# A change to a kernel

A Trainium2 kernel in raw Bass. Each change is traced through the code before it is run; then its result is given, and at the end why.

## The inputs

The reference program's inputs, by name, type and shape:

~~~text
dense_ctx: float32 [1024, 16]
ids: int32 [1024, 39]
tbl_0: float32 [1000, 16]
tbl_1: float32 [1250, 16]
tbl_2: float32 [1250, 16]
tbl_3: float32 [125000, 16]
tbl_4: float32 [12500, 16]
tbl_5: float32 [1000, 16]
tbl_6: float32 [125000, 16]
tbl_7: float32 [1250, 16]
tbl_8: float32 [125000, 16]
tbl_9: float32 [1000, 16]
tbl_10: float32 [12500, 16]
tbl_11: float32 [12500, 16]
tbl_12: float32 [125000, 16]
tbl_13: float32 [1000, 16]
tbl_14: float32 [125000, 16]
tbl_15: float32 [1250, 16]
tbl_16: float32 [12500, 16]
tbl_17: float32 [1000, 16]
tbl_18: float32 [1250, 16]
tbl_19: float32 [1000, 16]
tbl_20: float32 [1250, 16]
tbl_21: float32 [1000, 16]
tbl_22: float32 [125000, 16]
tbl_23: float32 [125000, 16]
tbl_24: float32 [1250, 16]
tbl_25: float32 [12500, 16]
tbl_26: float32 [1250, 16]
tbl_27: float32 [1000, 16]
tbl_28: float32 [1250, 16]
tbl_29: float32 [1000, 16]
tbl_30: float32 [1000, 16]
tbl_31: float32 [125000, 16]
tbl_32: float32 [1000, 16]
tbl_33: float32 [125000, 16]
tbl_34: float32 [1250, 16]
tbl_35: float32 [125000, 16]
tbl_36: float32 [12500, 16]
tbl_37: float32 [125000, 16]
tbl_38: float32 [1000, 16]
W_top1: float32 [272, 512]
b_top1: float32 [512]
W_top2: float32 [512, 256]
b_top2: float32 [256]
W_top3: float32 [256, 1]
L0_rec_w0: float32 [39, 39, 128]
L0_rec_w1: float32 [39, 64, 128]
L0_rec_w2: float32 [39, 64, 128]
L0_rec_b0: float32 [128]
L0_rec_b1: float32 [128]
L0_rec_b2: float32 [128]
~~~

## The kernel

This version passes the check below. Parts that the changes do not touch are left out, as marked.

~~~python
from contextlib import ExitStack
import concourse.bass as bass
from concourse import mybir
F32 = mybir.dt.float32
F32R = mybir.dt.float32r
BF16 = mybir.dt.bfloat16
I32 = mybir.dt.int32
ALU = mybir.AluOpType
ACT = mybir.ActivationFunctionType
AX_X = mybir.AxisListType.X
P = 128
FIELDS = 39
DIM = 16
SHIFTS = FIELDS // 2 + 1
SPC = P // FIELDS
ROWS0 = SPC * FIELDS
CHUNKS0 = -(-SHIFTS // SPC)
XROWS = FIELDS + CHUNKS0 * SPC - 1
UNITS = 128
HALF = UNITS // 2
CHUNKS = (FIELDS + 1) // 2
N = 512
DPT = N // P
TPB = DIM // DPT
PAIRS = CHUNKS // 2
PAIRS0 = -(-CHUNKS0 // 2)
KINDS = {1: "UPVPUPVPVP", 0: "UUUU", 2: "UUVUPUVPVP"}
ORDER = (1, 0, 2)
EARLY_OUT = (0, 2, 3) + (4,) * PAIRS
SPLITS = {layer: len(kinds) - kinds.count("U") for layer, kinds in KINDS.items()}
PE_ORDER = {1: (0, 1, 2, 3, 4, 5, 6, 7, 8, 9), 2: (0, 1, 2, 3, 4, 5, 6, 7, 8, 9)}
WHOLE_SLOTS = 6
SPLIT_SLOTS = 4
GATHERS_AFTER = {1: (0, 1, 0, 0, 8), 2: (2, 2, 2)}
GATHERS_EARLY = (20, 10, 9)
GATHERS_OF_TILE = (10, 10, 11, 8)
D2_AFTER = 6
XT_AFTER = 3
X1_AFTER = 2
TRANSPOSES_AFTER = 1
TILES_IN_PART_01 = 3
TILES_IN_PART_2 = 2
DEFER = 2
LOADS = 5
CPL = CHUNKS // LOADS
TWICE = 2
EMB_AFTER = 6
D0_AFTER = 4
AHEAD = 2
WARM_UP = 10
SMALL_RUNS = ((0, 3), (17, 22), (26, 31))
SMALL = tuple(f for start, stop in SMALL_RUNS for f in range(start, stop))
TABLE_ROWS = 125
TERMS = 3
IDS_PER_BANK = 4
FIRST_WARM_UP = 24
TABLES_OF_ACT = 4
FILL_UP = 10
GATHER_GROUPS = (12, 12, 8, 7)
class Tile:
    def __init__(self, first, turn=None):
        self.first, self.turn = first, turn
    def plus(self, n):
        return Tile(self.first + n, self.turn)
    def count(self, each, offset=0):
        fixed = each * self.first + offset
        return fixed if self.turn is None else self.turn * (each * TPB) + fixed
    def blocks(self, each=1, offset=0):
        fixed = each * (self.first // TPB) + offset
        return fixed if self.turn is None else self.turn * each + fixed
    def visits(self, ring, each=1, offset=0):
        fixed = each * (self.first // ring) + offset
        return fixed if self.turn is None else self.turn * (each * TPB // ring) + fixed
def wait(eng, semaphore, value):
    if not isinstance(value, int) or value > 0:
        eng.wait_ge(semaphore, value)
def build_kernel(nc, dense_ctx, ids, tables, W_top1, b_top1, W_top2, b_top2, W_top3,
                 w0, w1, w2, b0, b1, b2, y):
    B = ids.shape[0]
    BLOCKS = B // P
    TILES = BLOCKS * TPB
    CTX = dense_ctx.shape[1]
# ... lines 83 to 86 left out
    TURNS = (TILES - 2 * AHEAD) // TPB
    WEIGHT_LOADS = 12
    assert all(kinds[-1] != "U" for layer, kinds in KINDS.items() if layer)
    x_rows = nc.dram_tensor("x_rows", (TILES, XROWS, N), F32, kind="Internal").ap()
    w0_k = nc.dram_tensor("w0_k", (FIELDS, XROWS, UNITS), F32, kind="Internal").ap()
    w0_h = nc.dram_tensor("w0_h", (XROWS, FIELDS, UNITS), F32, kind="Internal").ap()
    with ExitStack() as ctx:
        def sb(name, shape, dt=F32):
            return ctx.enter_context(nc.sbuf_tensor(name, shape, dt))
        def bank(name):
            return ctx.enter_context(nc.psum_tensor(name, [P, N], F32))
        def sem(name):
            return ctx.enter_context(nc.semaphore(name))
        ident = sb("ident", [P, P])
# ... lines 101 to 105 left out
        def runs(places):
            found = []
            for n, (layer, c) in enumerate(places):
                if c == CHUNKS - 1:
                    continue
                if found and (layer, c) == (found[-1][1], found[-1][2] + found[-1][3]):
                    found[-1][3] += 1
                else:
                    found.append([n, layer, c, 1])
            return found
        w_whole = sb("w_whole", [P, len(whole_chunks), UNITS])
        w_head = sb("w_head", [P, len(split_chunks), UNITS], F32R)
        w_rest = sb("w_rest", [P, len(split_chunks), UNITS], F32R)
        bias = sb("bias", [P, 3])
        bias_t1 = sb("bias_t1", [P, M1])
        bias_t2 = sb("bias_t2", [P, M2])
        wt3 = sb("wt3", [P, M2])
        ctx_rows = sb("ctx_rows", [P, BLOCKS, CTX])
        idx_next = sb("idx_next", [P, FIELDS], I32)
        idx = sb("idx", [P, FIELDS], I32)
        gathered = sb("gathered", [P, FIELDS, DIM])
        emb = sb("emb", [P, SPC, FIELDS * DIM])
        xt_and_ctx = sb("xt_and_ctx", [HALF + CTX, 2, N])
        xt = xt_and_ctx[0:FIELDS]
        ctx_t = xt_and_ctx[HALF:HALF + CTX].rearrange("p a n -> p (a n)")
        x_shift = sb("x_shift", [P, CHUNKS0, N])
        ring = x_shift[0:FIELDS, 3, 0:XROWS]
        selector = x_shift[0:FIELDS, 1:3, :].rearrange("p c n -> p (c n)")[:, 0:CHUNKS0 * ROWS0]
        selector = selector.rearrange("p (c q) -> p c q", q=ROWS0)
        x_rep = sb("x_rep", [P, LOADS + TWICE, CPL, N])
        whole = sb("whole", [P, WHOLE_SLOTS, 2, N])
        head = sb("head", [P, SPLIT_SLOTS, 2, N], F32R)
        rest = sb("rest", [P, SPLIT_SLOTS, 2, N], F32R)
        w0a, w0b = (whole[:, slot].rearrange("p a n -> p (a n)")[:, 0:CHUNKS0 * UNITS]
                    .rearrange("p (c s) -> p c s", s=UNITS) for slot in range(2))
# ... lines 141 to 147 left out
        at = [0]
        def in_x_rep(rows, size, first=0):
            at[0] += size
            return flat[first:first + rows, at[0] - size:at[0]]
# ... lines 152 to 176 left out
        x0_bank = [bank("x0_even"), bank("x0_odd")]
        x12_banks = ctx.enter_context(nc.psum_tensor("x12_banks", [P, 2, N], F32))
        x1_bank, x2_bank = x12_banks[:, 0, :], x12_banks[:, 1, :]
        whole_psum = ctx.enter_context(nc.psum_tensor("whole_psum", [P, 2, N], F32))
# ... lines 181 to 205 left out
        s_ident0 = sem("ident_zeroed")
        s_ident = sem("ident_ready")
        s_ring = sem("ring_ready")
        s_first = sem("first_rows_copied")
        s_select = sem("first_shift_selected")
        s_ids0 = sem("first_ids_loaded")
        s_ids = sem("next_ids_loaded")
        s_idx = sem("idx_ready")
        s_gather = [sem(f"gather_landed_{g}") for g in range(len(GATHER_GROUPS))]
        s_emb = sem("emb_ready")
        s_x0 = sem("x0_transposed")
        s_xt = sem("xt_ready")
        s_stored = sem("x_rows_stored")
        s_shift = sem("x_shift_loaded")
        s_rep = [sem(f"x_rep_loaded_{g}") for g in range(LOADS + TWICE)]
        s_prod = sem("products_made")
        s_head = sem("heads_made")
        s_rest_p = sem("rests_made_by_pool")
        s_rest_v = sem("rests_made_by_vector")
        s_used = sem("products_used")
        s_split_h = sem("weight_heads_made")
        s_split = sem("weights_split")
        s_wt = sem("top_weights_loaded")
        s_zero = sem("ctx_terms_zeroed")
        s_wheads = sem("ctx_weight_heads_made")
# ... lines 231 to 245 left out
        s_out = sem("y_stored")
        def before(t, layer, j, kinds="UPV"):
            def among(which, upto=None):
                return sum(kind in kinds for kind in KINDS[which][:upto])
            here = among(layer, j)
            if t.turn is None and t.first < 0:
                return here
            last = t.turn is None and t.first == TILES - 1
            for which in ORDER[:ORDER.index(layer)]:
                if not (which == 0 and last):
                    here += among(which)
            return t.count(sum(among(which) for which in ORDER), among(0) + here)
        def number(t, layer, j, kinds):
            return before(Tile(t.first), layer, j, kinds)
        def rep_place(t, g):
            return g + LOADS if g < TWICE and t.first % 2 else g
        def wait_rep(eng, t, g):
            loads = 48 if g == LOADS - 1 else 32
            eng.wait_ge(s_rep[rep_place(t, g)], t.visits(2, loads, loads) if g < TWICE else t.count(loads, loads))
# ... lines 265 to 267 left out
        def earlier(t, layer, j, kinds, back):
            now = run_order.index((t.first, layer, j))
            found = [x for x in run_order[:now] if KINDS[x[1]][x[2]] in kinds]
            if len(found) < back:
                return None
            step, layer, j = found[-back]
            return Tile(step, t.turn), layer, j
        def kind_of(product):
            return KINDS[product[1]][product[2]]
        def wait_used(eng, product):
            t, layer, j = product
            place = j if layer == 0 else PE_ORDER[layer].index(j)
            eng.wait_ge(s_used, before(t, layer, 0) + place + 1)
        def wait_rest(eng, product):
            kind = kind_of(product)
            eng.wait_ge(s_rest_p if kind == "P" else s_rest_v, before(*product, kind) + 1)
        def split_slot(product):
            return number(*product, "PV") % SPLIT_SLOTS
        in_period = TPB * sum(kind in "UP" for kinds in KINDS.values() for kind in kinds)
        def ring_place(product):
            return number(*product, "UP") % in_period % WHOLE_SLOTS
        place_of = {(step, layer, j): ring_place((Tile(step), layer, j)) for step, layer, j in run_order
                    if KINDS[layer][j] in "UP"}
        def before_in_place(t, layer, j):
            now = run_order.index((t.first, layer, j))
            found = [x for x in run_order[:now] if place_of.get(x) == place_of[t.first, layer, j]]
            if not found:
                return None
            step, layer, j = found[-1]
            return Tile(step, t.turn), layer, j
        def whole_slot(product):
            return whole[:, ring_place(product)]
        def stage(t, layer):
            if t.turn is None and t.first < 0:
                return 0
            last = t.turn is None and t.first == TILES - 1
            return t.count(3, {1: 1, 0: 2, 2: 3}[layer] - (1 if last and layer == 2 else 0))
        def z_of(t, layer):
            return z[stage(Tile(t.first), layer) % 2]
        group_of = [g for g, size in enumerate(GATHER_GROUPS) for _ in range(size)]
        def wait_gathers(eng, t, groups):
            for g in groups:
                first = GATHER_GROUPS[g] - sum(group_of[f] == g for f in SMALL)
                eng.wait_ge(s_gather[g], t.blocks(16 * GATHER_GROUPS[g], 16 * first))
        def repeated(g):
            return CPL - (g == LOADS - 1)
        def by_two(g):
            return [[0, HALF], [2 * N, repeated(g)], [1, N]]
        def source(row, first, pattern):
            return bass.AP(tensor=row.tensor, offset=row.offset + first * N, ap=pattern)
        def steps(eng, body, turns=TURNS):
            for t in range(-AHEAD, LOOP0):
                body(Tile(t))
            with eng.Fori(0, turns) as turn:
                for k in range(TPB):
                    body(Tile(LOOP0 + k, turn))
            for t in range(LOOP0 + turns * TPB, TILES):
                body(Tile(t))
        def has_layers12(t):
            return t.turn is not None or t.first >= 0
        def has_layer0(t):
            return t.turn is not None or -1 <= t.first < TILES - 1
        def has_transposes(t):
            return t.turn is not None or t.first < TILES - AHEAD
        mlp_jobs = [(1, 0, m) for m in range(M1)] + [(2, 0, m) for m in range(M2)]
        mlp_jobs += [(1, 1, m) for m in range(M1)] + [(2, 1, m) for m in range(M2)] + [(3, 1, 0)]
        mlp_jobs.insert(M1 + M2 + 2, (3, 0, 0))
        assert B == 2 * N
        early_jobs = M1
        def mlp_bank(n):
            return mlp[2 + n % 2] if n < early_jobs else mlp[n % len(mlp)]
        small_groups = []
        for start, stop in SMALL_RUNS:
            for f in range(start, stop):
                i = SMALL.index(f)
# ... lines 343 to 345 left out
        def load_tables(eng, which):
            for i in which:
                eng.dma_start(small_table[:, before_small[i]:before_small[i + 1], :],
                              tables[SMALL[i]].rearrange("(p c) d -> p c d", p=TABLE_ROWS)).then_inc(s_table, 16)
        def is_first(t):
            return t.turn is None and t.first == 0
        def is_last(t):
            return t.turn is None and t.first == TILES - 1
        block = ctx.enter_context(nc.Block())
        @block.sync
        def _(sp):
# ... lines 357 to 359 left out
            def load_indices(t):
                copied = t.plus(1).blocks(1, 1)
                if t.first % TPB == TPB - 1 and (t.turn is not None or copied + 1 < BLOCKS):
                    sp.wait_ge(s_idx, copied)
                    rows = by_block[copied + 1] if t.turn is None else by_block[bass.ds(copied + 1, 1)]
                    sp.dma_start(idx_next[:], rows).then_inc(s_ids, 16)
            sp.dma_start(w0_k[:, 0:FIELDS, :], w0).then_inc(s_w0_ext, 16)
            sp.dma_start(w0_k[:, FIELDS:, :], w0[:, 0:XROWS - FIELDS, :]).then_inc(s_w0_ext, 16)
            sp.dma_start(w0_h[0:FIELDS, :, :], w0).then_inc(s_w0_ext, 16)
            sp.dma_start(w0_h[FIELDS:, :, :], w0[0:XROWS - FIELDS, :, :]).then_inc(s_w0_ext, 16)
            load_tables(sp, range(TABLES_OF_ACT, len(SMALL)))
            sp.dma_start(ctx_rows[:], dense_ctx.rearrange("(b p) c -> p b c", p=P)).then_inc(s_ctx_rows, 16)
# ... lines 372 to 387 left out
            for layer, w in ((1, w1), (2, w2)):
                rows = w.rearrange("h k s -> (h k) s")
                sp.dma_start(w_loaded[layer][:, 0:CHUNKS - 1, :],
                             rows[0:whole_rows].rearrange("(c p) s -> p c s", p=P)).then_inc(s_w, 16)
                for half in range(2):
                    sp.dma_start(w_loaded[layer][half * HALF:(half + 1) * HALF, CHUNKS - 1, :],
                                 rows[whole_rows:]).then_inc(s_w, 16)
            for n, b in enumerate((b0, b1, b2)):
                sp.dma_start(bias[:, n:n + 1], b.rearrange("(s a) -> s a", a=1)).then_inc(s_w, 16)
# ... lines 397 to 400 left out
            sp.dma_start(wt3[:], W_top3.rearrange("(c p) a -> p (c a)", p=P),
                         allow_slow_non_contiguous=True).then_inc(s_w, 16)
            def load_rep(t, groups):
                nxt = t.plus(1)
                row = x_rows[nxt.count(1)] if nxt.turn is None else x_rows[bass.ds(nxt.count(1), 1)]
                for g in groups:
                    user = t.plus(-1) if g < TWICE else t
                    if user.turn is not None or user.first >= 0:
                        sp.wait_ge(s_prod, before(user, 2, (g + 1) * (CPL // 2)))
                    elif t.first == 0 and g == 0:
                        sp.wait_ge(s_split, 1)
                    place = rep_place(nxt, g)
                    sp.dma_start(x_rep[0:HALF, place, 0:repeated(g)],
                                 source(row, 2 * CPL * g, by_two(g))).then_inc(s_rep[place], 16)
                    if g == LOADS - 1:
                        sp.dma_start(x_rep[:, place, CPL - 1, :],
                                     source(row, FIELDS - 1, [[0, P], [1, N]])).then_inc(s_rep[place], 16)
            def body(t):
                first = has_layer0(t) and not has_layers12(t)
                if has_layer0(t) and not first:
                    load_rep(t, range(TWICE))
                load_indices(t)
                if has_transposes(t):
                    nxt = t.plus(AHEAD)
                    row = x_rows[nxt.count(1)] if nxt.turn is None else x_rows[bass.ds(nxt.count(1), 1)]
                    wait(sp, s_xt, nxt.count(1, 1))
                    now = xt[:, nxt.first % 2, :]
                    sp.dma_start(source(row, 0, [[N, FIELDS], [1, N]]), now).then_inc(s_stored, 16)
                    if not first and has_layer0(t):
                        sp.wait_ge(s_prod, before(t, 0, PAIRS0))
                    sp.dma_start(source(row, FIELDS, [[N, XROWS - FIELDS], [1, N]]),
                                 now[0:XROWS - FIELDS, :]).then_inc(s_stored, 16)
                    if first:
                        load_rep(t, range(LOADS))
                        sp.wait_ge(s_prod, before(t, 0, PAIRS0))
                    wait(sp, s_stored, nxt.count(32, 32))
                    for r in range(SPC if has_layer0(t) else 0):
                        src = source(row, r, [[N, FIELDS], [SPC * N, CHUNKS0], [1, N]])
                        sp.dma_start(x_shift[FIELDS * r:FIELDS * (r + 1), :, :], src).then_inc(s_shift, 16)
                if has_layer0(t) and not first:
                    load_rep(t, range(TWICE, LOADS))
            steps(sp, body, TURNS - 2)
            sp.wait_ge(s_prod, before(Tile(TILES - 2), 2, PAIRS))
            sp.dma_start(wt1, W_top1[0:2 * P].rearrange("(c p) m -> p c m", p=P)).then_inc(s_wt, 16)
            sp.dma_start(wt1c, W_top1[2 * P:]).then_inc(s_wt, 16)
            sp.dma_start(wt2, W_top2.rearrange("(c p) m -> p c m", p=P)).then_inc(s_wt, 16)
            sp.wait_ge(s_w0_load, 16 * 2 * SPC)
            sp.wait_ge(s_out, 16)
        @block.gpsimd
        def _(pool):
            def copy_indices():
                nc.gpsimd.tensor_copy(idx[:], idx_next[:]).then_inc(s_idx, 1)
            def gather(f):
                nc.gpsimd.indirect_dma_start(
                    gathered[:, f, :], None, tables[f],
                    bass.IndirectOffsetOnAxis(ap=idx[:, f:f + 1], axis=0)).then_inc(s_gather[group_of[f]], 16)
            def rests(t, layer, fields, refill=None):
                split = [j for j, kind in enumerate(KINDS[layer]) if kind == "P"]
                for n, j in enumerate(split):
                    product = t, layer, j
                    if refill is not None and j == split[-2]:
                        pool.wait_ge(s_emb, refill)
                        pool.wait_ge(s_ids, refill * 16)
                    if refill is not None and j == split[-1]:
                        pool.wait_ge(s_idx, refill)
                    pool.wait_ge(s_head, before(t, layer, j, "PV") + 1)
                    nc.gpsimd.tensor_tensor(rest[:, split_slot(product)], whole_slot(product),
                                            head[:, split_slot(product)].bitcast(F32),
# ... lines 469 to 479 left out
            nc.gpsimd.affine_select(out=ident[:], in_=ident[:], compare_op=ALU.not_equal, fill=1.0,
                                    base=0, pattern=[[-1, P]], channel_multiplier=1).then_inc(s_ident, 1)
            for each in row_kinds:
                at = sum(row_kinds[:row_kinds.index(each)])
# ... lines 484 to 497 left out
            def body(t):
                if not has_layers12(t):
                    return
                ahead = t.plus(AHEAD)
                k = ahead.first % TPB
                refill = None
                if t.turn is None and t.first < LOOP0:
                    fields = early[:GATHERS_EARLY[1 + t.first]]
                    del early[:GATHERS_EARLY[1 + t.first]]
                elif t.turn is None and ahead.blocks(1, 1) >= BLOCKS:
                    fields = []
                else:
                    first = sum(GATHERS_OF_TILE[:k])
                    fields = list(range(first, first + GATHERS_OF_TILE[k]))
                    if k == 0:
                        refill = ahead.blocks(1, 1)
                rests(t, 1, fields, refill)
                rests(t, 2, fields)
            steps(pool, body, TURNS - 1)
        @block.scalar
        def _(act):
            load_tables(act, range(TABLES_OF_ACT))
            act.wait_ge(s_ctx_t, 1)
            for half in range(B // N):
                nc.scalar.copy(ctx_t[:, half * N:(half + 1) * N], mlp[half][0:CTX, :]).then_inc(s_ctx, 1)
            act.wait_ge(s_table, 16 * len(SMALL))
            nc.scalar.copy(table_terms[:, :, 0, :], small_table).then_inc(s_high, 1)
            act.wait_ge(s_left, 1)
            nc.scalar.copy(table_terms[:, :, 1, :], small_left).then_inc(s_mid, 1)
            act.wait_ge(s_w, 16 * WEIGHT_LOADS)
            for layer in (1, 2):
                n = split_chunks.index((layer, CHUNKS - 1))
# ... lines 530 to 532 left out
            for n, layer, c, count in runs(split_chunks):
                mm = nc.scalar.copy(w_head[:, n:n + count, :], w_loaded[layer][:, c:c + count, :])
            mm.then_inc(s_split_h, 1)
            def relu(out, z_rows, b):
                return nc.scalar.activation(out, z_rows, ACT.Relu, bias=b)
            def relu_by_sample(direct, t, z_rows, b):
                d = t.first % TPB * DPT
                return relu(direct[:, :, d:d + DPT].rearrange("p b d -> p d b"),
                            z_rows.rearrange("p (d b) -> p d b", d=DPT), b)
            def mlp_out(n):
                layer, half, m = mlp_jobs[n]
                full = mlp_bank(n)
                act.wait_ge(s_mm, n + 1)
                if layer == 1:
                    relu(h1[half][:, m, :], full, bias_t1[:, m:m + 1]).then_inc(s_act, 1)
                elif layer == 2:
                    relu(h2[:, m, half * N:(half + 1) * N], full, bias_t2[:, m:m + 1]).then_inc(s_act, 1)
                else:
                    nc.scalar.copy(y_row[:, half * N:(half + 1) * N], full[0:1, :]).then_inc(s_act, 1)
            def load_odd_rows(t, groups):
                nxt = t.plus(1)
                row = x_rows[nxt.count(1)] if nxt.turn is None else x_rows[bass.ds(nxt.count(1), 1)]
                act.wait_ge(s_stored, nxt.count(32, 32))
                for g in groups:
                    user = t.plus(-1) if g < TWICE else t
                    if user.turn is not None or user.first >= 0:
                        act.wait_ge(s_prod, before(user, 2, (g + 1) * (CPL // 2)))
                    place = rep_place(nxt, g)
                    act.dma_start(x_rep[HALF:P, place, 0:repeated(g)],
                                  source(row, 2 * CPL * g + 1, by_two(g))).then_inc(s_rep[place], 16)
            def heads(t, layer, upto=None, start=0, loads={}):
                split = [j for j, kind in enumerate(KINDS[layer]) if kind != "U"]
                for j in split[start:upto]:
                    product = t, layer, j
                    act.wait_ge(s_prod, before(t, layer, j) + 1)
                    last = earlier(t, layer, j, "PV", SPLIT_SLOTS)
                    if last is not None:
                        wait_used(act, last)
                    src = whole_slot(product) if kind_of(product) == "P" else whole_psum[:]
                    nc.scalar.copy(head[:, split_slot(product)], src).then_inc(s_head, 1)
                    if j in loads:
                        load_odd_rows(t, loads[j])
            def out_layer2(t):
                act.wait_ge(s_used, before(t, 2, PAIRS))
                if t.first % TPB == 0:
                    wait(act, s_part2, t.blocks())
                elif t.first % TPB == TILES_IN_PART_2:
                    wait(act, s_sum2, t.blocks())
                relu_by_sample(direct2, t, z_of(t, 2)[:], bias[:, 2:3]).then_inc(s_d2, 1)
            def spread(t):
                wait_gathers(act, t, range(len(GATHER_GROUPS)))
                if is_first(t):
                    act.wait_ge(s_small, len(small_groups))
                wait(act, s_x0, t.count(1))
                nc.scalar.copy(emb[:], gathered[:].rearrange("p f d -> p (f d)").unsqueeze(1)
                               .to_broadcast([P, SPC, FIELDS * DIM])).then_inc(s_emb, 1)
            def next_block_starts(t):
                first = t.plus(AHEAD + 1)
                return first.first % TPB == 0 and (first.turn is not None or first.first < TILES)
            def transposed(t):
                nxt = t.plus(AHEAD)
                act.wait_ge(s_x0, nxt.count(1, 1))
                wait(act, s_stored, nxt.count(32, -32))
                nc.scalar.copy(xt[:, nxt.first % 2, :],
                               x0_bank[nxt.first % 2][0:FIELDS, :]).then_inc(s_xt, 1)
            def wait_direct01(t):
                if t.first % TPB == 0:
                    wait(act, s_part01, t.blocks())
                elif t.first % TPB == TILES_IN_PART_01:
                    wait(act, s_sum01, t.blocks())
            def out_layer1(t):
                zz = z_of(t, 1)
                act.wait_ge(s_used, before(t, 1, PAIRS))
                relu(x2_bank[0:HALF, :], zz[0:HALF, :], bias[0:HALF, 1:2]).then_inc(s_x2, 1)
                relu(x2_bank[HALF:P, :], zz[0:HALF, :], bias[0:HALF, 1:2]).then_inc(s_x2, 1)
                wait_direct01(t)
                relu_by_sample(direct01[HALF:P], t, zz[HALF:P, :], bias[HALF:P, 1:2]).then_inc(s_d01, 1)
            def next_x1(t):
                zz = z_of(t, 0)
                act.wait_ge(s_used, before(t, 0, PAIRS0))
                relu(x1_bank[0:HALF, :], zz[0:HALF, :], bias[0:HALF, 0:1]).then_inc(s_x1, 1)
                relu(x1_bank[HALF:P, :], zz[0:HALF, :], bias[0:HALF, 0:1]).then_inc(s_x1, 1)
            def next_direct(t):
                nxt = t.plus(1)
                wait_direct01(nxt)
                relu_by_sample(direct01[0:HALF], nxt, z_of(t, 0)[HALF:P, :], bias[HALF:P, 0:1]).then_inc(s_d01, 1)
            def body(t):
                if not has_layers12(t):
                    if not has_layer0(t):
                        spread(Tile(0))
                    if has_transposes(t):
                        transposed(t)
                    if not has_layer0(t):
                        nc.scalar.copy(x_shift[0:ROWS0, 0, :], x0_bank[0][0:ROWS0, :]).then_inc(s_first, 1)
                    else:
                        load_odd_rows(t, range(LOADS))
                        next_x1(t)
                        next_direct(t)
                    return
                for n in range(SPLITS[1] + 1):
                    if n == D2_AFTER and (t.turn is not None or t.first > 0):
                        out_layer2(t.plus(-1))
                    if n == XT_AFTER and has_transposes(t):
                        transposed(t)
                    heads(t, 1, start=n, upto=n + 1, loads={1: [0], 2: [1]} if has_layer0(t) else {})
                out_layer1(t)
                for n in range(SPLITS[2] + 1):
                    if n == X1_AFTER and has_layer0(t):
                        next_x1(t)
                    if n == EMB_AFTER and next_block_starts(t):
                        spread(t.plus(AHEAD + 1))
                    if n == D0_AFTER and has_layer0(t):
                        next_direct(t)
                    if is_last(t):
                        for job in range(EARLY_OUT[n], EARLY_OUT[n + 1]):
                            mlp_out(job)
                    heads(t, 2, start=n, upto=n + 1, loads={6: [2], 7: [3], 9: [4]} if has_layer0(t) else {})
            steps(act, body, TURNS - 1)
            out_layer2(Tile(TILES - 1))
            for n in range(early_jobs, len(mlp_jobs)):
                mlp_out(n)
            act.wait_ge(s_act, len(mlp_jobs))
            act.dma_start(y.rearrange("b a -> a b"), y_row).then_inc(s_out, 16)
            act.wait_ge(s_out, 16)
        @block.vector
        def _(dve):
            nc.vector.memset(ident[:], 0.0).then_inc(s_ident0, 1)
            for w in (w0a, w0b):
                nc.vector.memset(w, 0.0).then_inc(s_w0_zero, 1)
            dve.wait_ge(s_ids0, 16)
            nc.vector.tensor_copy(ids_f, idx[:]).then_inc(s_ids_f, 1)
            dve.wait_ge(s_row_ids, len(row_kinds))
            for i, each in enumerate(rows_of):
                at = sum(row_kinds[:row_kinds.index(each)])
                dve.wait_ge(s_ids_bank, min(i // IDS_PER_BANK * IDS_PER_BANK + IDS_PER_BANK, len(SMALL)))
                nc.vector.tensor_tensor(
                    onehots[:, before_small[i]:before_small[i + 1], :],
# ... lines 670 to 675 left out
            dve.wait_ge(s_ident, 1)
            nc.vector.tensor_copy(ring[:, 0:FIELDS], ident[0:FIELDS, 0:FIELDS]).then_inc(s_ring, 1)
            nc.vector.tensor_copy(ring[:, FIELDS:XROWS], ident[0:FIELDS, 0:XROWS - FIELDS]).then_inc(s_ring, 1)
            dve.wait_ge(s_ring, 2)
            windows = bass.AP(tensor=ring[:].tensor, offset=ring[:].offset,
# ... lines 681 to 690 left out
            def split_ctx(half):
                now = ctx_t[:, half * N:(half + 1) * N]
                dve.wait_ge(s_ctx, 2)
                if half:
                    dve.wait_ge(s_mm, M1)
                for rows in (low, high):
                    nc.vector.tensor_copy(ctx_terms[rows, :], now).then_inc(s_cheads, 1)
                dve.wait_ge(s_cheads, 2 * (half + 1))
                nc.vector.tensor_tensor(ctx_terms[middle, :], now, ctx_terms[high, :].bitcast(F32),
                                        ALU.subtract).then_inc(s_crest, 1)
# ... lines 701 to 724 left out
            def product(t, layer, j, xk, x0, rows):
                now = t, layer, j
                if kind_of(now) == "V":
                    out = whole_psum
                    last = earlier(t, layer, j, "V", 1)
                    if last is not None:
                        wait_rest(dve, last)
                else:
                    out = whole_slot(now)
                    last = before_in_place(t, layer, j)
                    if last is not None and kind_of(last) == "U":
                        wait_used(dve, last)
                    elif last is not None:
                        wait_rest(dve, last)
                width = x0.shape[1]
                nc.vector.tensor_tensor(out[0:rows, 0:width, :],
                                        xk[0:rows, :].unsqueeze(1).to_broadcast([rows, width, N]),
                                        x0, ALU.mult).then_inc(s_prod, 1)
            def split_top_weights():
                dve.wait_ge(s_wt, 48)
                dve.wait_ge(s_zero, 2)
                for rows in (low, middle, high):
                    nc.vector.tensor_copy(wt1c_terms[rows, :], wt1c).then_inc(s_wheads, 1)
                dve.wait_ge(s_wheads, 3)
                nc.vector.tensor_tensor(wt1c_terms[high, :], wt1c, wt1c_terms[high, :].bitcast(F32),
                                        ALU.subtract).then_inc(s_wrest, 1)
            def rest_of(product):
                dve.wait_ge(s_head, before(*product, "PV") + 1)
                nc.vector.tensor_tensor(rest[:, split_slot(product)], whole_psum[:],
                                        head[:, split_slot(product)].bitcast(F32),
                                        ALU.subtract).then_inc(s_rest_v, 1)
            def layer12(t, layer, xk):
                later = []
                for j in range(PAIRS):
                    if layer == 1 and (2 * j) % CPL == 0:
                        wait_rep(dve, t, 2 * j // CPL)
                    c = 2 * j % CPL
                    product(t, layer, j, xk, x_rep[:, rep_place(t, 2 * j // CPL), c:c + 2, :], P)
                    if KINDS[layer][j] == "V":
                        later.append(j)
                    while later and (later[0] <= j - DEFER or j == PAIRS - 1 or
                                     KINDS[layer][j + 1] == "V"):
                        rest_of((t, layer, later.pop(0)))
            def add_tiles(direct, tiles, done):
                nc.vector.tensor_reduce(direct[:, :, DIM], direct[:, :, 0:tiles * DPT], AX_X, ALU.add).then_inc(done, 1)
            def add_rest(out, direct, tiles, t, part, done):
                b = t.blocks()
                cols = out[:, b * P:(b + 1) * P] if t.turn is None else out[:, bass.ds(b * P, P)]
                dve.wait_ge(part, t.blocks(1, 1))
                nc.vector.tensor_reduce(cols, direct[:, :, tiles * DPT:], AX_X, ALU.add).then_inc(done, 1)
            def add_rest_of_block(t):
                dve.wait_ge(s_d01, t.count(2, 2))
                add_rest(sum01, direct01, TILES_IN_PART_01, t, s_part01, s_sum01)
                dve.wait_ge(s_d2, t.count(1, 1))
                add_rest(sum2, direct2, TILES_IN_PART_2, t, s_part2, s_sum2)
            def add_in_gap(t):
                last = t.plus(-1)
                if t.first % TPB == 0 and (t.turn is not None or t.first > 0):
                    add_rest_of_block(last)
                if t.first % TPB == TILES_IN_PART_2:
                    dve.wait_ge(s_d2, last.count(1, 1))
                    add_tiles(direct2, TILES_IN_PART_2, s_part2)
                if t.first % TPB == TILES_IN_PART_01:
                    dve.wait_ge(s_d01, last.count(2, 2))
                    add_tiles(direct01, TILES_IN_PART_01, s_part01)
            def body(t):
                if has_layers12(t):
                    dve.wait_ge(s_x1, t.count(2, 2))
                    layer12(t, 1, x1_bank)
                if has_layer0(t):
                    nxt = t.plus(1)
                    dve.wait_ge(s_xt, nxt.count(1, 1))
                    wait(dve, s_shift, nxt.count(16 * SPC))
                    for j in range(PAIRS0):
                        c = slice(2 * j, min(2 * j + 2, CHUNKS0))
                        if has_layers12(t):
                            product(t, 0, j, x0_bank[nxt.first % 2], x_shift[0:ROWS0, c, :], ROWS0)
                        else:
                            dve.wait_ge(s_first, 1)
                            dve.wait_ge(s_select, j + 1)
                            product(t, 0, j, x_shift[0:ROWS0, 0, :],
                                    first_shift[j][0:ROWS0, 0:c.stop - c.start, :], ROWS0)
                if is_last(t):
                    split_top_weights()
                if has_layers12(t):
                    add_in_gap(t)
                    dve.wait_ge(s_x2, t.count(2, 2))
                    layer12(t, 2, x2_bank)
            steps(dve, body)
# ... lines 814 to 816 left out
        def _(pe):
# ... lines 818 to 823 left out
            for b in range(BLOCKS):
                mm = nc.tensor.transpose(mlp[b * P // N][0:CTX, b * P % N:b * P % N + P],
                                         ctx_rows[:, b, :], ident[:])
            mm.then_inc(s_ctx_t, 1)
            def keep_busy(count):
                for n in range(count):
                    nc.tensor.matmul(z[1][:], onehots[:, n % 4, :],
                                     onehots[:, 0:N // P, :].rearrange("p c b -> p (c b)"), start=True, stop=True)
            pe.wait_ge(s_onehot, len(SMALL))
            keep_busy(FIRST_WARM_UP)
            pe.wait_ge(s_low, 1)
            for i in range(len(SMALL)):
                for c in range(before_small[i], before_small[i + 1]):
                    mm = nc.tensor.matmul(small_sums[i], onehots[:, c, :],
                                          table_terms[:, c, :, :].rearrange("p s d -> p (s d)"),
                                          start=(c == before_small[i]), stop=(c == before_small[i + 1] - 1))
                mm.then_inc(s_summed, 1)
            pe.wait_ge(s_small, len(small_groups))
            wait_gathers(pe, Tile(0), range(3))
            keep_busy(WARM_UP)
            pe.wait_ge(s_w0, 1)
            def select(j):
                for i in range(2 * j, min(2 * j + 2, CHUNKS0)):
                    mm = nc.tensor.matmul(first_shift[j][0:ROWS0, i - 2 * j, :], selector[:, i, :], xt[:, 0, :],
                                          start=True, stop=True)
                mm.then_inc(s_select, 1)
            def layer12(t, layer, j):
                zz = z_of(t, layer)
                now = t, layer, j
                if kind_of(now) == "U":
                    pe.wait_ge(s_prod, before(*now) + 1)
                    terms = [(w_whole[:, whole_chunks.index((layer, 2 * j + i)), :], whole_slot(now)[:, i, :])
                             for i in range(2)]
                else:
                    wait_rest(pe, now)
                    terms = []
                    for i in range(2):
                        n = split_chunks.index((layer, 2 * j + i))
                        hd, rs = head[:, split_slot(now), i, :], rest[:, split_slot(now), i, :]
                        if 2 * j + i < CHUNKS - 1:
                            terms += [(w_rest[:, n, :], hd), (w_head[:, n, :], hd), (w_head[:, n, :], rs)]
                        else:
                            terms += [(w_head[:, n, :], hd), (w_rest[:, n, :], rs)]
                for i, (w, x) in enumerate(terms):
                    mm = nc.tensor.matmul(zz[:], w, x, start=(j == PE_ORDER[layer][0] and i == 0),
                                          stop=(j == PE_ORDER[layer][-1] and i == len(terms) - 1))
                mm.then_inc(s_used, 1)
            def mlp_job(n):
# ... lines 872 to 875 left out
                if layer == 1:
                    terms = [(wt1c_terms[:, units], ctx_terms[:]), (wt1[:, 0, units], sum01[:, cols]),
                             (wt1[:, 1, units], sum2[:, cols])]
                    if m == 0:
                        pe.wait_ge(s_crest, half + 1)
                        pe.wait_ge(s_sum01, TILES // TPB * (half + 1) // (B // N))
                        pe.wait_ge(s_sum2, TILES // TPB * (half + 1) // (B // N))
                elif layer == 2:
                    terms = [(wt2[:, c, units], h1[half][:, c, :]) for c in range(M1)]
# ... lines 885 to 890 left out
                for i, (w, x) in enumerate(terms):
                    if layer > 1:
                        pe.wait_ge(s_act, mlp_jobs.index((layer - 1, half, i)) + 1)
                    mm = nc.tensor.matmul(out, w, x, start=(i == 0), stop=(i == len(terms) - 1))
                mm.then_inc(s_mm, 1)
            def layer0(t, j):
                pe.wait_ge(s_prod, before(t, 0, j) + 1)
                for i in range(2 * j, min(2 * j + 2, CHUNKS0)):
                    mm = nc.tensor.matmul(z_of(t, 0)[:], w0s[0:ROWS0, i, :],
                                          whole_slot((t, 0, j))[0:ROWS0, i - 2 * j, :],
                                          start=(i == 0), stop=(i == CHUNKS0 - 1))
                mm.then_inc(s_used, 1)
            def body(t):
                if has_layers12(t):
                    wait(pe, s_d01, t.count(2, 1))
                    for j in PE_ORDER[1][:TRANSPOSES_AFTER]:
                        layer12(t, 1, j)
                if has_transposes(t):
                    nxt = t.plus(AHEAD)
                    if nxt.first % TPB == 0:
                        wait(pe, s_emb, nxt.blocks(1, 1))
                    if has_layers12(t):
                        pe.wait_ge(s_prod, before(t.plus(-1), 0, PAIRS0))
                    out = x0_bank[nxt.first % 2]
                    for i in range(DPT):
                        d = nxt.first % TPB * DPT + i
                        rows = emb[:].rearrange("p r (f d) -> p (r f) d", d=DIM)[:, :, d]
                        mm = nc.tensor.transpose(out[0:ROWS0, i * P:(i + 1) * P], rows, ident[:])
                    mm.then_inc(s_x0, 1)
                if has_layers12(t):
                    for j in PE_ORDER[1][TRANSPOSES_AFTER:]:
                        layer12(t, 1, j)
                if has_layer0(t):
                    if has_layers12(t):
                        wait(pe, s_d2, t.count(1))
                    if not has_layers12(t):
                        pe.wait_ge(s_ring, 3)
                        pe.wait_ge(s_xt, 1)
                        pe.wait_ge(s_ctx, 2)
                        for j in range(2):
                            select(j)
                    for j in range(PAIRS0):
                        layer0(t, j)
                        if not has_layers12(t) and j + 2 < PAIRS0:
                            select(j + 2)
                    if not has_layers12(t):
                        pe.wait_ge(s_split, 1)
                        pe.wait_ge(s_split_h, 1)
                        for n in range(FILL_UP):
                            nc.tensor.matmul(z[1][:], w_head[:, n % (N // UNITS), :],
                                             w_head[:, 0:N // UNITS, :].rearrange("p c s -> p (c s)"),
                                             start=True, stop=True)
                if has_layers12(t):
                    if has_layer0(t):
                        wait(pe, s_d01, t.count(2, 2))
                    else:
                        pe.wait_ge(s_wrest, 1)
                        pe.wait_ge(s_wt, 48)
                        for n in range(early_jobs):
                            mlp_job(n)
                        wait(pe, s_d2, t.count(1))
                    for j in PE_ORDER[2]:
                        layer12(t, 2, j)
# ... lines 954 to 956 left out
def kernel(**inputs):
# ... lines 958 to 965 left out
    for name in ["dense_ctx", "ids"] + tables + rest:
        a = np.ascontiguousarray(inputs[name])
        arrays["in_" + name] = a
        aps[name] = nc.dram_tensor("in_" + name, a.shape, mybir.dt.from_np(a.dtype), kind="ExternalInput").ap()
    y = nc.dram_tensor("y", (inputs["ids"].shape[0], 1), F32, kind="ExternalOutput").ap()
# ... lines 971 to 974 left out
~~~

## The check

Each version is built for the chip and then run in the instruction-level simulator with its race detector on. The run must end, and the outputs must be finite and agree with the reference within bounds. A version can fail by a data race, a semaphore race, a deadlock, NaN or inf, wrong values, a read of memory that it has not written, or a refusal by the build. The simulator fills memory that was never written with NaN and refuses most reads of bytes that still belong to an earlier tile.

## Change 1, to the kernel above

~~~diff
--- before.py
+++ after.py
@@ -36,6 +36,9 @@
 GATHERS_OF_TILE = (10, 10, 11, 8)
 D2_AFTER = 6
 XT_AFTER = 3
+X0_AFTER = 2
+DIM_GROUPS = ((0, 1), (2,), (3,), (4, 5))
+FIRST_DIM = (0, 3, 6, 9, 12, 13)
 X1_AFTER = 2
 TRANSPOSES_AFTER = 1
 TILES_IN_PART_01 = 3
@@ -125,6 +128,10 @@
         idx = sb("idx", [P, FIELDS], I32)
         gathered = sb("gathered", [P, FIELDS, DIM])
         emb = sb("emb", [P, SPC, FIELDS * DIM])
+        emb_by_dim = emb[:, 0, :].rearrange("p (d f) -> p d f", f=FIELDS)
+        free_of_emb = emb[:, 1:SPC, :].rearrange("p r q -> p (r q)")
+        x0_rows = free_of_emb[:, 0:N]
+        turned = free_of_emb[:, N:N + SPC * P].rearrange("p (g b) -> p g b", b=P)
         xt_and_ctx = sb("xt_and_ctx", [HALF + CTX, 2, N])
         xt = xt_and_ctx[0:FIELDS]
         ctx_t = xt_and_ctx[HALF:HALF + CTX].rearrange("p a n -> p (a n)")
@@ -215,6 +222,8 @@
         s_emb = sem("emb_ready")
         s_x0 = sem("x0_transposed")
         s_xt = sem("xt_ready")
+        s_x0_rows = sem("x0_rows_loaded")
+        s_x0_copied = sem("x0_copied")
         s_stored = sem("x_rows_stored")
         s_shift = sem("x_shift_loaded")
         s_rep = [sem(f"x_rep_loaded_{g}") for g in range(LOADS + TWICE)]
@@ -313,8 +322,8 @@
             return CPL - (g == LOADS - 1)
         def by_two(g):
             return [[0, HALF], [2 * N, repeated(g)], [1, N]]
-        def source(row, first, pattern):
-            return bass.AP(tensor=row.tensor, offset=row.offset + first * N, ap=pattern)
+        def source(row, first, pattern, column=0):
+            return bass.AP(tensor=row.tensor, offset=row.offset + first * N + column, ap=pattern)
         def steps(eng, body, turns=TURNS):
             for t in range(-AHEAD, LOOP0):
                 body(Tile(t))
@@ -327,6 +336,13 @@
             return t.turn is not None or t.first >= 0
         def has_layer0(t):
             return t.turn is not None or -1 <= t.first < TILES - 1
+        def packed(t):
+            return t.turn is not None or t.first >= AHEAD
+        def stored(t):
+            plain = t.turn is None and t.first < AHEAD + 2
+            return t.count(32, 32) if plain else t.count(32 * DPT, -32 * (DPT - 1) * (AHEAD + 2) + 32 * DPT)
+        def x0_loads(t):
+            return t.turn is not None or t.first > AHEAD
         def has_transposes(t):
             return t.turn is not None or t.first < TILES - AHEAD
         mlp_jobs = [(1, 0, m) for m in range(M1)] + [(2, 0, m) for m in range(M2)]
@@ -424,19 +440,38 @@
                     nxt = t.plus(AHEAD)
                     row = x_rows[nxt.count(1)] if nxt.turn is None else x_rows[bass.ds(nxt.count(1), 1)]
                     wait(sp, s_xt, nxt.count(1, 1))
-                    now = xt[:, nxt.first % 2, :]
-                    sp.dma_start(source(row, 0, [[N, FIELDS], [1, N]]), now).then_inc(s_stored, 16)
-                    if not first and has_layer0(t):
-                        sp.wait_ge(s_prod, before(t, 0, PAIRS0))
-                    sp.dma_start(source(row, FIELDS, [[N, XROWS - FIELDS], [1, N]]),
-                                 now[0:XROWS - FIELDS, :]).then_inc(s_stored, 16)
+                    if packed(t):
+                        for i in range(DPT):
+                            d = nxt.first % TPB * DPT + i
+                            g = min(d // SPC, DIM // SPC - 1) if d < DIM - 1 else DIM // SPC
+                            rows = (d - FIRST_DIM[g]) * FIELDS
+                            slot = turned[:, g % SPC, :]
+                            sp.dma_start(source(row, 0, [[N, FIELDS], [1, P]], i * P),
+                                         slot[rows:rows + FIELDS, :]).then_inc(s_stored, 16)
+                            if i == DPT - 1:
+                                sp.wait_ge(s_prod, before(t, 0, PAIRS0))
+                            sp.dma_start(source(row, FIELDS, [[N, XROWS - FIELDS], [1, P]], i * P),
+                                         slot[rows:rows + XROWS - FIELDS, :]).then_inc(s_stored, 16)
+                    else:
+                        now = xt[:, nxt.first % 2, :]
+                        sp.dma_start(source(row, 0, [[N, FIELDS], [1, N]]), now).then_inc(s_stored, 16)
+                        if not first and has_layer0(t):
+                            sp.wait_ge(s_prod, before(t, 0, PAIRS0))
+                        sp.dma_start(source(row, FIELDS, [[N, XROWS - FIELDS], [1, N]]),
+                                     now[0:XROWS - FIELDS, :]).then_inc(s_stored, 16)
                     if first:
                         load_rep(t, range(LOADS))
                         sp.wait_ge(s_prod, before(t, 0, PAIRS0))
-                    wait(sp, s_stored, nxt.count(32, 32))
+                    wait(sp, s_stored, stored(nxt))
                     for r in range(SPC if has_layer0(t) else 0):
                         src = source(row, r, [[N, FIELDS], [SPC * N, CHUNKS0], [1, N]])
                         sp.dma_start(x_shift[FIELDS * r:FIELDS * (r + 1), :, :], src).then_inc(s_shift, 16)
+                    if x0_loads(nxt):
+                        if packed(t):
+                            wait(sp, s_x0_copied, t.count(1, -1))
+                        for r in range(SPC):
+                            sp.dma_start(x0_rows[FIELDS * r:FIELDS * (r + 1), :],
+                                         source(row, 0, [[N, FIELDS], [1, N]])).then_inc(s_x0_rows, 16)
                 if has_layer0(t) and not first:
                     load_rep(t, range(TWICE, LOADS))
             steps(sp, body, TURNS - 2)
@@ -552,7 +587,8 @@
             def load_odd_rows(t, groups):
                 nxt = t.plus(1)
                 row = x_rows[nxt.count(1)] if nxt.turn is None else x_rows[bass.ds(nxt.count(1), 1)]
-                act.wait_ge(s_stored, nxt.count(32, 32))
+                if 0 in groups:
+                    wait(act, s_stored, stored(nxt))
                 for g in groups:
                     user = t.plus(-1) if g < TWICE else t
                     if user.turn is not None or user.first >= 0:
@@ -584,17 +620,33 @@
                 if is_first(t):
                     act.wait_ge(s_small, len(small_groups))
                 wait(act, s_x0, t.count(1))
-                nc.scalar.copy(emb[:], gathered[:].rearrange("p f d -> p (f d)").unsqueeze(1)
-                               .to_broadcast([P, SPC, FIELDS * DIM])).then_inc(s_emb, 1)
+                if is_first(t):
+                    nc.scalar.copy(emb[:], gathered[:].rearrange("p f d -> p (f d)").unsqueeze(1)
+                                   .to_broadcast([P, SPC, FIELDS * DIM])).then_inc(s_emb, 1)
+                else:
+                    nc.scalar.copy(emb_by_dim, gathered[:].rearrange("p f d -> p d f")).then_inc(s_emb, 1)
             def next_block_starts(t):
                 first = t.plus(AHEAD + 1)
                 return first.first % TPB == 0 and (first.turn is not None or first.first < TILES)
             def transposed(t):
                 nxt = t.plus(AHEAD)
                 act.wait_ge(s_x0, nxt.count(1, 1))
+                if packed(t):
+                    wait(act, s_stored, stored(nxt.plus(-1)))
+                    groups = DIM_GROUPS[nxt.first % TPB]
+                    first, count = groups[0] % SPC, len(groups)
+                    nc.scalar.copy(turned[0:ROWS0, first:first + count, :],
+                                   x0_bank[0][0:ROWS0, 0:count * P].rearrange("p (g b) -> p g b", b=P)
+                                   ).then_inc(s_xt, 1)
+                    return
                 wait(act, s_stored, nxt.count(32, -32))
                 nc.scalar.copy(xt[:, nxt.first % 2, :],
                                x0_bank[nxt.first % 2][0:FIELDS, :]).then_inc(s_xt, 1)
+            def copy_x0(t):
+                nxt = t.plus(1)
+                wait(act, s_x0_rows, nxt.count(16 * SPC, -16 * SPC * AHEAD))
+                act.wait_ge(s_prod, before(t.plus(-1), 0, PAIRS0))
+                nc.scalar.copy(x0_bank[1][0:ROWS0, :], x0_rows[0:ROWS0, :]).then_inc(s_x0_copied, 1)
             def wait_direct01(t):
                 if t.first % TPB == 0:
                     wait(act, s_part01, t.blocks())
@@ -632,6 +684,8 @@
                 for n in range(SPLITS[1] + 1):
                     if n == D2_AFTER and (t.turn is not None or t.first > 0):
                         out_layer2(t.plus(-1))
+                    if n == X0_AFTER and has_layer0(t) and x0_loads(t.plus(1)):
+                        copy_x0(t)
                     if n == XT_AFTER and has_transposes(t):
                         transposed(t)
                     heads(t, 1, start=n, upto=n + 1, loads={1: [0], 2: [1]} if has_layer0(t) else {})
@@ -793,12 +847,15 @@
                     layer12(t, 1, x1_bank)
                 if has_layer0(t):
                     nxt = t.plus(1)
-                    dve.wait_ge(s_xt, nxt.count(1, 1))
+                    if x0_loads(nxt):
+                        wait(dve, s_x0_copied, nxt.count(1, -AHEAD))
+                    else:
+                        dve.wait_ge(s_xt, nxt.count(1, 1))
                     wait(dve, s_shift, nxt.count(16 * SPC))
                     for j in range(PAIRS0):
                         c = slice(2 * j, min(2 * j + 2, CHUNKS0))
                         if has_layers12(t):
-                            product(t, 0, j, x0_bank[nxt.first % 2], x_shift[0:ROWS0, c, :], ROWS0)
+                            product(t, 0, j, x0_bank[1 if x0_loads(nxt) else nxt.first % 2], x_shift[0:ROWS0, c, :], ROWS0)
                         else:
                             dve.wait_ge(s_first, 1)
                             dve.wait_ge(s_select, j + 1)
@@ -911,8 +968,13 @@
                         wait(pe, s_emb, nxt.blocks(1, 1))
                     if has_layers12(t):
                         pe.wait_ge(s_prod, before(t.plus(-1), 0, PAIRS0))
-                    out = x0_bank[nxt.first % 2]
-                    for i in range(DPT):
+                    if packed(t):
+                        wait(pe, s_xt, nxt.count(1))
+                    out = x0_bank[0 if packed(t) else nxt.first % 2]
+                    for i, g in enumerate(DIM_GROUPS[nxt.first % TPB] if packed(t) else ()):
+                        rows = emb[:, 0, FIRST_DIM[g] * FIELDS:(FIRST_DIM[g] + SPC) * FIELDS]
+                        mm = nc.tensor.transpose(out[0:ROWS0, i * P:(i + 1) * P], rows, ident[:])
+                    for i in range(0 if packed(t) else DPT):
                         d = nxt.first % TPB * DPT + i
                         rows = emb[:].rearrange("p r (f d) -> p (r f) d", d=DIM)[:, :, d]
                         mm = nc.tensor.transpose(out[0:ROWS0, i * P:(i + 1) * P], rows, ident[:])
~~~

### Trace

1. Hunks in order.
   - Constants `X0_AFTER`, `DIM_GROUPS`, `FIRST_DIM`.
   - Views of `emb`: `emb_by_dim` (row 0), `x0_rows` and `turned` (rows 1 and 2).
   - Semaphores `s_x0_rows`, `s_x0_copied`.
   - `source` gains a column; helpers `packed`, `stored`, `x0_loads`.
   - sync: packed stores from `turned`, three loads into `x0_rows`.
   - scalar: `load_odd_rows` waits only for group 0; `spread` writes `emb_by_dim` after block 0; `transposed` copies bank 0 to `turned`; `copy_x0` writes `x0_bank[1]`.
   - vector: layer 0 waits on `s_x0_copied` and reads bank 1.
   - tensor: packed transposes go to bank 0, with a new wait on `s_xt`.

2. Sizes. SPC=3, ROWS0=117, CHUNKS0=7, XROWS=59, DPT=TPB=4; B=1024 gives BLOCKS=8, TILES=32, TURNS=7. `LOOP0` is in left-out lines; `GATHERS_EARLY[1 + t.first]` with three entries fits LOOP0=2. Packed then starts at t=2, making tile 4, the first tile of block 1. `free_of_emb` has 2·624=1248 columns; `x0_rows` takes 0–511 and `turned` 512–895. No allocation grows.

3. Do the dimension groups hold the right rows? `FIRST_DIM` is (0,3,6,9,12,13); the last slice ends at (13+3)·39=624, in bounds. Group g transposes to row (d−first)·39+f, which is `rows = (d - FIRST_DIM[g]) * FIELDS`.
   - Dims 0–3 use groups 0,1 in slots 0,1.
   - Dims 4–7 use group 1 (kept in slot 1) and new group 2 in slot 2.
   - Dims 8–11 use group 2 (kept) and new group 3 in slot 0.
   - Dims 12–14 use group 4 in slot 1; dim 15 uses group 5 in slot 2 at row 78. The copy has first=4%3=1, count=2.
   
   Each kept slot survives until its use. The column offset `i * P` matches the old transpose columns, and both store shapes, [39,128] and [20,128], match their sources.

4. Does `stored` count correctly? Plain tiles 0–3 give 32(t+1), so 128 at tile 3. The formula gives 128t−256: 128 at t=3, 256 at t=4, where 128+8·16=256 is issued. Thus `Tile(3, turn)` and `Tile(3)` agree. Tile 31 gives 3712. The count closes.

5. Can `turned` be overwritten while a store reads it? `transposed` waits `stored(nxt.plus(-1))`: 128 at t=2, 256 at t=3, every store of the preceding tile. The next stores need `wait(sp, s_xt, nxt.count(1, 1))`, given after that copy. Completion counts, not issue order, protect the slots; the Trainium skill's DMA page asks for just the full count. No later increment can meet the wait, because later stores are not yet issued. Closed.

6. Is the removed wait in `load_odd_rows` missed? Layer 1 has split products 1,2,3,5…; j=1 carries `[0]`, and groups 1 to 4 follow on the same engine. The one early call uses `range(LOADS)`, which contains 0. The observed value never drops. In steady state group 0 is issued before `transposed(t)` at n=3, so stores of tile t+2 cannot fill its count. At t=-1 those of tile 1 follow sync's own wait for 32. Closed.

7. Who reads old `emb` when the views are first written? At t=1 sync loads tile 3 into `x0_rows`. Sync has waited `s_xt` for 4; scalar gave it after `s_x0` reached 4, so all four replicated-layout transposes are finished. `spread(Tile(4))` waits `s_x0` for 4 and writes only row 0. `turned` is first written at t=2 after `s_x0` is 5. `spread(Tile(8))` at t=5 waits for 8, past tile 7's transpose. The tensor side waits `s_emb` for 2 before tile 4. The new order is written by `p f d -> p d f` under the same name. Closed.

8. Run the `x0_rows` chain. Loads begin with tile 3, so after tile n the count is 48(n−2). `copy_x0(t)` waits 48(t+1)−96: 48 at t=2, 96 at t=3, 1392 at t=30. Loads are 48 each, all issued ones included.
   The next load, tile t+2, waits `s_x0_copied` for t−1: 1 at t=2, given by `copy_x0(2)`. Vector waits `nxt.count(1, -AHEAD)`, also t−1. Those three copies fill partitions r·39+f, all 117, as the old bank had. The DRAM source is read only after `stored(nxt)`. Data and counts agree.

9. Could that chain deadlock? `copy_x0(t)` needs the load issued in sync's body t−1, which needs layer 0 products of t−1. Those need `copy_x0(t-1)`, earlier. Sync's wait on `s_x0_copied` follows its `s_xt` wait; scalar performs `copy_x0` at n=2 and `transposed` at n=3, so it is already met. Tensor's `s_xt` wait at t=2 is 4, given by `transposed(1)` one tile earlier. `before(t, 0, PAIRS0)` at i=3 still precedes the `x_shift` loads; products do not wait for that last store. No cycle.

10. Bank 1. Tile 3 is transposed there at t=1 and copied to `xt` by `transposed(1)`, which waits `s_x0`. `copy_x0(2)` overwrites it after `s_x0_rows`, whose loads depend on `s_xt`=4. Its other wait, `before(t.plus(-1), 0, PAIRS0)`, covers vector's previous reads. Vector then waits for the copy before reading. At t=1 vector still takes tile 2 from bank 0, through the unchanged `s_xt` wait of 3.
    Bank 0: at t=2 tensor waits those t=1 products and `s_xt` for 4; later its only reader is scalar, covered by `s_xt`. The PSUM page's collision rule is met in both banks.

11. Legality. The scalar copy into PSUM is fp32 on 117 partitions from 0; the PSUM page permits 4-byte writes. DMA touches SBUF and DRAM only. Transposes have 128 input partitions, 117 columns and unit-step outputs within one bank. Scalar's strided read of `gathered` steps only in free dimensions.

12. The tail. Tile 31 is transposed at t=29 and copied at t=30; t=31 has no layer 0. Which banks `mlp` names is left out, as is part of `mlp_job`. If it reuses the x0 banks, tensor waits `s_wrest`, incremented by vector after waiting for `copy_x0(30)`, itself after `transposed(29)`; their readers are covered.

13. No fault was found. The riskiest access is the DMA write into `x0_rows`, inside the former replicated `emb`: its first write is closed by `wait(sp, s_xt, nxt.count(1, 1))`, its reuse by `wait(sp, s_x0_copied, t.count(1, -1))`. Forecast: it passes, with residual doubt in the left-out aliases.

Verdict before the run: it passes the check (chance of passing: 90 in 100).

### Result

The version passed the check. It also gave the right result on a Trainium2 chip.

## Why change 1 passed

A near version deadlocked:

~~~text
DeadlockException: Deadlock detected!
simulate(): machine quiescent with 18 timeline(s) still parked — deadlock:
  Core 0: SP waits for an instruction of its own.
  The program has branches, so an instruction said to be still to come may never run.
  Core 0: SP is stuck at I-612 (DMACopy, kernel.py:468): x_rows_stored (Sem134) is 2720 and must be >= 2816. SP I-630 (DMACopy, kernel.py:457) would add 16, but comes 12 instructions after this wait, on the same engine; 13 more instructions would add to it.
  Core 0: DVE is stuck at I-3005 (RegisterAlu, just before kernel.py:794): x_rep_loaded_2 (Sem138) is 752 and must be >= 768. ACT I-1697 (DMACopy, ke
~~~

From that version to this one:

~~~diff
--- before.py
+++ after.py
@@ -338,5 +338,5 @@
             return t.turn is not None or -1 <= t.first < TILES - 1
         def packed(t):
-            return t.turn is not None
+            return t.turn is not None or t.first >= AHEAD
         def stored(t):
             plain = t.turn is None and t.first < AHEAD + 2
~~~

The riskiest place is the join between the `Fori` part and the unrolled tail in `steps`. `stored` expects 32 increments per tile up to tile 3 and 128 from tile 4 on, whichever copy of the body runs. `packed` chooses which stores are issued. The two agree because `packed` returns `t.turn is not None or t.first >= AHEAD`, so tail tiles store in packed form too.

The near version had only `t.turn is not None`. Sync runs `steps(sp, body, TURNS - 2)`, five turns of four, so with `LOOP0` at 2 (its value is left out) its tail begins at t=22 and stores tile 24. Through tile 23 the count is 128·23−256=2688. The plain path adds 32, giving 2720, while `stored(Tile(24))` asks for 128·24−256=2816. The message prints both values. Later stores sit behind that wait on the same engine, so it never ends. Vector then stops on `x_rep_loaded_2`: 752 is 23·32 plus one 16, likely scalar's half for tile 23, because sync's half comes after its stuck wait.

The rule comes from the code and the message: stores issued and value awaited must switch at the same tile on every engine, though their tails start at t=22, 26 and 30.

The trace in hindsight. Step 4 decided it: 128t−256 is matched by eight stores of 16 for every tile from 4. Step 2 set `packed` from t=2, but no step ran the unrolled tail of each engine, where the near version failed; the `or t.first >= AHEAD` term was used without being tested.

Step 9 is inexact at t=2: "Those need `copy_x0(t-1)`, earlier". `copy_x0(1)` is not called, since `x0_loads(Tile(2))` is false; the t=1 products wait for `s_xt` at 3. The no-cycle finding stands.

Step 2 inferred `LOOP0` as 2; the near version's 2816 fits it. Step 12 rested on left-out `mlp` lines; the passing run reported no conflict there.

To carry over. When a change picks between two store paths by tile and a formula counts their increments, check that the path predicate and the formula switch at the same tile in the prologue, the loop and each engine's own unrolled tail.
